# Rescheduling the in-place transposition of the kept panels and the Vector engine's norm steps in the second pass

A Trainium2 kernel in raw Bass, reviewed for correctness before it was run.

## The reference

~~~python
import numpy as np
import jax
import jax.numpy as jnp
def _softmax(x, axis=-1):
    return jax.nn.softmax(x, axis=axis)
def _gelu(x):
    return jax.nn.gelu(x, approximate=True)
def _silu(x):
    return jax.nn.silu(x)
def _sigmoid(x):
    return jax.nn.sigmoid(x)
def _layernorm(x, axis=-1, eps=1e-05):
    m = jnp.mean(x, axis=axis, keepdims=True)
    v = jnp.var(x, axis=axis, keepdims=True)
    return (x - m) / jnp.sqrt(v + eps)
def _scatter_add(tgt, idx, src, axis=0):
    return tgt.at[idx].add(src)
def _segment_sum(src, seg, n):
    return jax.ops.segment_sum(src, seg, n)
kernel_name = 'mk_adj_resnorm_d1_adj_r2_19b1af'
def setup_inputs(seed: int=0):
    np.random.seed(seed)
    _w = jnp.asarray
    def _rec_inputs():
        import jax
        import jax.numpy as jnp
        _gk = jax.random.key(seed)
        x = 0.0001732 + 1 * jax.random.normal(jax.random.fold_in(_gk, 1), (5120, 64), jnp.float32)
        _a = jax.random.bernoulli(jax.random.fold_in(_gk, 2), 0.00078125, (5120, 5120))
        _a = jnp.logical_or(_a, jnp.swapaxes(_a, -1, -2))
        _a = jnp.logical_or(_a, jnp.eye(5120, dtype=bool))
        _af = _a.astype(jnp.float32)
        _af = _af * jax.random.uniform(jax.random.fold_in(_gk, 3), (5120, 5120), jnp.float32, 0.05, 0.02)
        adj = _af
        return (x, adj)
    x, adj = _rec_inputs()
    def _L0_gnn_setup():
        import jax, jax.numpy as jnp
        import numpy as np
        N_USERS = 2048
        N_ITEMS = 3072
        EMB = 64
        LN_EPS = 1e-05
        key = jax.random.key(seed)
        ks = jax.random.split(key, 10)
        N = N_USERS + N_ITEMS
        ego = jax.random.normal(ks[0], (N, EMB), jnp.float32)
        adj = (jax.random.uniform(ks[1], (N, N), jnp.float32) < 0.01).astype(jnp.float32) * 0.02
        xav = float(np.sqrt(6.0 / (EMB + EMB)))
        W_u = jax.random.uniform(ks[2], (EMB, EMB), jnp.float32, -xav, xav)
        W_i = jax.random.uniform(ks[3], (EMB, EMB), jnp.float32, -xav, xav)
        diag_u = jax.random.uniform(ks[4], (N_USERS,), jnp.float32, 0.99, 1.01)
        diag_i = jax.random.uniform(ks[5], (N_ITEMS,), jnp.float32, 0.99, 1.01)
        par_u = jax.random.uniform(ks[6], (2,), jnp.float32, 0.0, 0.99)
        par_i = jax.random.uniform(ks[7], (2,), jnp.float32, 0.0, 0.99)
        ln_gamma = jnp.ones((EMB,), jnp.float32)
        ln_beta = jnp.zeros((EMB,), jnp.float32)
        return {'ego_embeddings': ego, 'adj': adj, 'W_u': W_u, 'diag_u': diag_u, 'par_u': par_u, 'W_i': W_i, 'diag_i': diag_i, 'par_i': par_i, 'ln_gamma': ln_gamma, 'ln_beta': ln_beta}
    _L0_gnn_all = _L0_gnn_setup()
    _L0_gnn_in = {k: v for k, v in _L0_gnn_all.items() if k in ('W_u', 'diag_u', 'par_u', 'W_i', 'diag_i', 'par_i', 'ln_gamma', 'ln_beta')}
    del _L0_gnn_all
    return {'x': x, 'adj': adj, 'L0_gnn_W_u': _L0_gnn_in['W_u'], 'L0_gnn_diag_u': _L0_gnn_in['diag_u'], 'L0_gnn_par_u': _L0_gnn_in['par_u'], 'L0_gnn_W_i': _L0_gnn_in['W_i'], 'L0_gnn_diag_i': _L0_gnn_in['diag_i'], 'L0_gnn_par_i': _L0_gnn_in['par_i'], 'L0_gnn_ln_gamma': _L0_gnn_in['ln_gamma'], 'L0_gnn_ln_beta': _L0_gnn_in['ln_beta']}
def reference(x, adj, L0_gnn_W_u, L0_gnn_diag_u, L0_gnn_par_u, L0_gnn_W_i, L0_gnn_diag_i, L0_gnn_par_i, L0_gnn_ln_gamma, L0_gnn_ln_beta):
    import jax
    import jax.numpy as jnp
    def _L0_gnn_ref(ego_embeddings, adj, W_u, diag_u, par_u, W_i, diag_i, par_i, ln_gamma, ln_beta):
        import jax, jax.numpy as jnp
        import numpy as np
        N_USERS = 2048
        N_ITEMS = 3072
        EMB = 64
        LN_EPS = 1e-05
        nu = diag_u.shape[0]
        res = ego_embeddings
        ego_u = ego_embeddings[:nu]
        ego_i = ego_embeddings[nu:]
        u = par_u[0] * par_u[1] * (diag_u[:, None] * ego_u @ W_u) + ego_u
        i = par_i[0] * par_i[1] * (diag_i[:, None] * ego_i @ W_i) + ego_i
        e = jnp.concatenate([u, i], axis=0)
        h = adj @ (adj.T @ e)
        mu = jnp.mean(h, axis=-1, keepdims=True)
        var = jnp.var(h, axis=-1, keepdims=True)
        out = (h - mu) * jax.lax.rsqrt(var + LN_EPS) * ln_gamma + ln_beta + res
        return out
    x = _layernorm(x + _L0_gnn_ref(x, adj, L0_gnn_W_u, L0_gnn_diag_u, L0_gnn_par_u, L0_gnn_W_i, L0_gnn_diag_i, L0_gnn_par_i, L0_gnn_ln_gamma, L0_gnn_ln_beta), axis=-1)
    return x
_drawn_inputs = setup_inputs
def setup_inputs(seed=0):
    import zlib
    import numpy as np
    out = dict(_drawn_inputs(seed))
    spreads = {'L0_gnn_ln_gamma': (1.0, 0.2), 'L0_gnn_ln_beta': (0.0, 0.1)}
    factors = {'L0_gnn_diag_u': 8.0, 'L0_gnn_W_i': 6.067, 'L0_gnn_diag_i': 8.0}
    for name, (base, spread) in spreads.items():
        noise = np.random.default_rng([zlib.crc32(name.encode()), seed]).standard_normal(out[name].shape)
        drawn = base * np.exp(spread * noise) if base else spread * noise
        out[name] = jnp.asarray(drawn.astype(out[name].dtype))
    for name, factor in factors.items():
        out[name] = (out[name] * factor).astype(out[name].dtype)
    return out
~~~

## The kernel before

This version passed the check below.

~~~python
from contextlib import ExitStack
import concourse.bass as bass
from concourse import mybir
F32 = mybir.dt.float32
ALU = mybir.AluOpType
ACT = mybir.ActivationFunctionType
P = 128
Q = 32
SLABS = 4
EPS = 1e-05
def gnn_layer(nc, x, adj, weights, diags, vectors, constants, n_users, out):
    N, D = x.shape
    NT = N // P
    NU = n_users // P
    KEPT = 8
    RINGED = NT - KEPT
    SLAB = N // SLABS
    BANKS = N // 2 // 512
    PIECE = N // BANKS
    GROUPS = SLAB // P
    PG = 2
    PIECES = GROUPS // PG
    ROWS = 256
    R = ROWS // Q
    NBLOCKS = N // ROWS
    TPB = ROWS // P
    NB = RINGED // TPB
    S = 3
    TW = 4 * ROWS
    BESIDE = ([(0, n) for n in range(7)], [(0, n) for n in range(7, 10)] + [(1, n) for n in range(4)],
              [(1, n) for n in range(4, 10)])
    ROUNDS = KEPT // 2
    TURNS = {3: range(0, 3), 4: range(3, 7), 5: range(7, 11), 6: range(11, 15), 7: range(15, 20)}
    EARLY = 2
    PP = 5
    AFTER = {0: (), 2: (0, 2), 3: (0, 2, 4), 4: (0, 1, 2, 4), 5: (0, 1, 2, 3, 4)}
    assert D == 64 and NB == 3 * ROUNDS + 4 and KEPT + (KEPT - EARLY) * PP == NT - 2
    with ExitStack() as ctx:
        def sb(name, shape):
            return ctx.enter_context(nc.sbuf_tensor(name, shape, F32))
        def sem(name):
            return ctx.enter_context(nc.semaphore(name))
        t_at = S * PG * P * R
        y_at = t_at + S * TW
        y_width = 2 * BANKS * 4 * D
        ring = sb("ring", [P, y_at + y_width])
        y_sb = ring[:, y_at:y_at + y_width]
        assert BANKS * PIECE <= t_at and t_at + BANKS * PIECE <= y_at + y_width
        yt_sb = [ring[:, t_at + k * 512:t_at + (k + 1) * 512] for k in range(BANKS)]
        kept = sb("kept", [P, KEPT * N])
        x_all = sb("x_all", [P, NT * D])
        const_sb = sb("const_sb", [P, P + D])
        ident = const_sb[:, 0:P]
        fold_sb = const_sb[:, P:P + D]
        vec_sb = sb("vec_sb", [P, 2 * D + 4])
        gamma_sb = vec_sb[:, 0:D]
        beta_sb = vec_sb[:, D:2 * D]
        par = vec_sb[:, 2 * D:2 * D + 4]
        small = sb("small", [P, (TPB + 1) * P + 2 * 512])
        ks_sb = small[:, 0:512]
        diag_sb = small[0:NBLOCKS, 0:ROWS]
        xd = small[:, 512:512 + P]
        xt = small[:, 512 + P:512 + 2 * P]
        e_sb = [small[:, 512 + 2 * P + s * D:512 + 2 * P + (s + 1) * D] for s in range(2)]
        ht_sb = small[:, 0:(TPB + 1) * P]
        kt_sb = [small[:, (TPB + 1) * P + s * 512:(TPB + 1) * P + (s + 1) * 512] for s in range(2)]
        wz = sb("wz", [P, 3 * D])
        w_sb = wz[:, 0:D]
        du = wz[:, D:D + NT]
        di = wz[:, D + NT:D + 2 * NT]
        cf = wz[:, D + 2 * NT:D + 3 * NT]
        assert D + 3 * NT <= 3 * D
        z_sb = [wz[:, r * D:(r + 1) * D] for r in range(3)]
        stat = sb("stat", [P, 43])
        par_prod = stat[:, 0:2]
        eps = stat[:, 39:40]
        ss = stat[:, 0:3]
        sd = stat[:, 3:6]
        rstd = stat[:, 6:9]
        bn = [stat[:, 9 + 6 * r:15 + 6 * r] for r in range(3)]
        mv = stat[:, 27:33]
        sd2 = stat[:, 33:36]
        rstd2 = stat[:, 36:39]
        shift = stat[:, 40:43]
        bank = [ctx.enter_context(nc.psum_tensor(f"bank{b}", [P, 512], F32)) for b in range(8)]
        xt_ps, e_ps = bank[5], bank[6]
        h_ps = [bank[0], bank[1], bank[2]]
        hk_ps = [bank[3], bank[4]]
        kt_ps = bank[7]
        hp_ps = bank[5]
        junk_ps = bank[6]
        yt_back = [bank[5], bank[6], bank[7], bank[0], bank[1]]
        vec_in = sem("vec_in")
        w_in = sem("w_in")
        diag_in = sem("diag_in")
        x_in = sem("x_in")
        x_rest_in = sem("x_rest_in")
        piece_in = [[sem(f"piece_in{s}_{k}") for k in range(BANKS)] for s in range(2)]
        kept_in = [sem(f"kept_in{s}") for s in range(KEPT)]
        zeroed = sem("zeroed")
        diag_t = sem("diag_t")
        factors = sem("factors")
        xd_ready = sem("xd_ready")
        xt_turned = sem("xt_turned")
        xt_ready = sem("xt_ready")
        xw_ready = sem("xw_ready")
        e_ready = sem("e_ready")
        x2_ready = sem("x2_ready")
        bank_done = sem("bank_done")
        yt_out_v = sem("yt_out_v")
        yt_out_a = sem("yt_out_a")
        y_turned = sem("y_turned")
        y_out_v = sem("y_out_v")
        y_out_a = sem("y_out_a")
        raw_in = [sem(f"raw_in{s}") for s in range(S)]
        t_ready = sem("t_ready")
        t_used = sem("t_used")
        ks_ready = sem("ks_ready")
        kt_turned = sem("kt_turned")
        kt_back = sem("kt_back")
        kt_ready = sem("kt_ready")
        kt_used = sem("kt_used")
        ht_ready = sem("ht_ready")
        hp_ready = sem("hp_ready")
        ss_ready = sem("ss_ready")
        sd_ready = sem("sd_ready")
        rstd_ready = sem("rstd_ready")
        z_scaled = sem("z_scaled")
        z_times_gamma = sem("z_times_gamma")
        z_ready = sem("z_ready")
        bn_ready = sem("bn_ready")
        mv_ready = sem("mv_ready")
        sd2_ready = sem("sd2_ready")
        rstd2_ready = sem("rstd2_ready")
        shift_ready = sem("shift_ready")
        out_ready = sem("out_ready")
        stored = sem("stored")
        block = ctx.enter_context(nc.Block())
        adj_panels = adj.rearrange("(b p s) c -> b s p c", p=P, s=TPB)
        x_blocks = x.rearrange("(b p s) d -> p b (s d)", p=P, s=TPB)
        out_blocks = out.rearrange("(b p s) d -> p b (s d)", p=P, s=TPB)
        x_by_block = x_all[:, :].rearrange("p (b c) -> p b c", b=NBLOCKS)
        adj_slabs = adj.rearrange("(b i r) (g c) -> b g i r c", i=Q, r=R, g=SLABS)
        def moving(piece, half):
            return piece.rearrange("p g (m h c) -> p h g m c", m=2, h=2)[:, half]
        def of_bank(panel, k):
            return panel.rearrange("p (g k c) -> p k g c", g=SLABS, k=BANKS)[:, k]
        def of_slabs(ap):
            return ap.rearrange("p (g a j) -> p g a j", g=SLABS, j=Q)
        def by_slab(ap):
            return ap.rearrange("p (a g j) -> p g a j", g=SLABS, j=Q)
        def slot(s, k):
            at = s * t_at + k * PIECE
            return ring[:, at:at + PIECE].rearrange("p (g c) -> p g c", g=SLABS)
        def kept_slot(s):
            return kept[:, s * N:(s + 1) * N]
        def y_of(group, u, half):
            at = ((2 * group + u) * 2 + half) * D
            return y_sb[:, at:at + D]
        def t_slot(n):
            return ring[:, t_at + (n % S) * TW:t_at + (n % S + 1) * TW]
        def x_tile(t):
            return x_all[:, bass.ds(t * D, D)]
        def raw_slot(piece):
            at = piece % S * PG * P * R
            return ring[:, at:at + PG * P * R]
        def groups_beside(p):
            if isinstance(p, int) and p < KEPT:
                return list(TURNS.get(p, []))
            if isinstance(p, int) and p >= NT - 2:
                return []
            first = EARLY * GROUPS - 2 * KEPT
            return [2 * p + first, 2 * p + (first + 1)]
        def rounds(eng, visit):
            def three(i):
                for u in range(3):
                    done = None if u == 1 or (u == 0 and is_at(i, 0)) else 2 * i + (0 if u == 2 else -1)
                    visit(i, u, [(2 * i + o, o, n) for o, n in BESIDE[u]], done)
            three(0)
            with eng.Fori(1, ROUNDS) as i:
                three(i)
            for b in range(3 * ROUNDS, NB):
                visit(b // 3, b % 3, [], KEPT - 1 if b == 3 * ROUNDS else None)
        def job_tiles(done):
            return TPB if done is None else TPB + 1
        def tile_of(b, r, done):
            return TPB * b + r if r < TPB else NT - KEPT + done
        def is_at(b, value):
            return isinstance(b, int) and b == value
        @block.sync
        def _(sp):
            def load_kept(s):
                t = NT - KEPT + s
                sp.dma_start(kept_slot(s), adj_panels[t // TPB, t % TPB]).then_inc(kept_in[s], 16)
            load_kept(0)
            sp.dma_start(x_by_block[:, NB:], x_blocks[:, NB:]).then_inc(x_in, 16)
            sp.dma_start(vec_sb[:, :], vectors.to_broadcast([P, 2 * D + 4])).then_inc(vec_in, 16)
            sp.dma_start(w_sb, weights).then_inc(w_in, 16)
            load_kept(1)
            load_kept(2)
            sp.dma_start(x_by_block[:, :NB], x_blocks[:, :NB]).then_inc(x_rest_in, 16)
            for s in range(3, KEPT):
                load_kept(s)
            for s in range(2):
                for k in range(BANKS):
                    sp.dma_start(slot(s, k), of_bank(adj_panels[0, s], k)).then_inc(piece_in[s][k], 16)
            with sp.Fori(1, RINGED // 2) as i:
                for s in range(2):
                    panel = adj_panels[bass.ds(i, 1), s].rearrange("b p c -> (b p) c")
                    for k in range(BANKS):
                        sp.wait_ge(bank_done, 2 * BANKS * i + (BANKS * (KEPT + s - 2) + k + 1))
                        sp.dma_start(slot(s, k), of_bank(panel, k)).then_inc(piece_in[s][k], 16)
            def load(i, u, beside, done):
                b = 3 * i + u
                for q in range(PIECES):
                    if is_at(b, 0) and q < S:
                        sp.wait_ge(bank_done, BANKS * (NT - 2) + min(PG * (q + 1), BANKS))
                    else:
                        sp.wait_ge(t_ready, b * GROUPS + PG * (q + 1 - S))
                    dst = raw_slot(PIECES * u + q)
                    for g in range(SLABS):
                        src = adj_slabs[bass.ds(b, 1), g, :, :, P * PG * q:P * PG * (q + 1)]
                        sp.dma_start(dst[Q * g:Q * (g + 1)].rearrange("i (r c) -> i r c", r=R),
                                     src.rearrange("b i r c -> (b i) r c")).then_inc(raw_in[(PIECES * u + q) % S], 16)
            rounds(sp, load)
        @block.gpsimd
        def _(pool):
            nc.gpsimd.memset(wz[:, D:D + 2 * NT], 0.0).then_inc(zeroed, 1)
            def norm_sum(b, done):
                tiles = job_tiles(done)
                pool.wait_ge(z_scaled, b + 1)
                z = wz[:, 0:tiles * D]
                nc.gpsimd.tensor_tensor(z.rearrange("p (t d) -> p t d", d=D), z.rearrange("p (t d) -> p t d", d=D),
                                        gamma_sb.rearrange("p (t d) -> p t d", t=1).to_broadcast([P, tiles, D]),
                                        ALU.mult).then_inc(z_times_gamma, 1)
                pool.wait_ge(z_times_gamma, b + 1)
                for r in range(tiles):
                    last = nc.gpsimd.tensor_tensor(z_sb[r], z_sb[r], x_tile(tile_of(b, r, done)), ALU.add)
                last.then_inc(z_ready, 1)
            def add(i, u, beside, done):
                b = 3 * i + u
                if not is_at(b, 0):
                    norm_sum(b - 1, done)
            rounds(pool, add)
            norm_sum(NB - 1, None)
        @block.scalar
        def _(act):
            act.dma_start(diag_sb, diags).then_inc(diag_in, 16)
            act.dma_start(const_sb[:, :], constants).then_inc(diag_in, 16)
            def turn_out(p):
                act.wait_ge(xt_turned, p + 1)
                if not is_at(p, 0):
                    act.wait_ge(xw_ready, p)
                nc.scalar.copy(xt, xt_ps[:, 0:P]).then_inc(xt_ready, 1)
            def kept_stage(k, n):
                if not (is_at(k, 0) and n == 0):
                    act.wait_ge(kt_turned, k * GROUPS + n)
                panel = kept[:, bass.ds(k * N, N)].rearrange("p (g n a j) -> p n g a j", g=SLABS, n=GROUPS, j=Q)
                nc.scalar.copy(by_slab(ks_sb), panel[:, n]).then_inc(ks_ready, 1)
            def kept_out(k, n):
                if not is_at(k, KEPT - 1):
                    kept_stage(k + (n + 1) // GROUPS, (n + 1) % GROUPS)
                elif n + 1 < GROUPS:
                    kept_stage(k, n + 1)
                else:
                    act.wait_ge(kt_turned, KEPT * GROUPS)
                panel = kept[:, bass.ds(k * N, N)].rearrange("p (a n c) -> p n a c", a=4, n=GROUPS)
                nc.scalar.copy(panel[:, n], kt_ps[:, :].rearrange("p (a c) -> p a c", a=4)).then_inc(kt_back, 1)
            turn_out(0)
            with act.Fori(1, min(TURNS) + 1) as p:
                turn_out(p)
            act.wait_ge(bank_done, BANKS * (EARLY + 1))
            kept_stage(0, 0)
            for p, turns in TURNS.items():
                for group in turns:
                    kept_out(group // GROUPS, group % GROUPS)
                    if group == turns[0]:
                        turn_out(p + 1)
            def turn_kept(k):
                for u in range(PP):
                    kept_out(k, 2 * u)
                    turn_out(PP * k + (KEPT - PP * EARLY + u + 1))
                    kept_out(k, 2 * u + 1)
            act.wait_ge(bank_done, BANKS * KEPT)
            with act.Fori(EARLY, KEPT - 1) as k:
                turn_kept(k)
            turn_kept(KEPT - 1)
            turn_out(NT - 1)
            for k in range(3, BANKS):
                act.wait_ge(bank_done, BANKS * (NT - 1) + k + 1)
                nc.scalar.copy(by_slab(yt_sb[k]), of_slabs(bank[k][:, :])).then_inc(yt_out_a, 1)
            for k in (1, 3):
                act.wait_ge(y_turned, k + 1)
                nc.scalar.copy(y_sb[:, k * 512:(k + 1) * 512], yt_back[k][:, :]).then_inc(y_out_a, 1)
            def kept_copy(k, n):
                if not (is_at(k, 0) and n < 2):
                    act.wait_ge(kt_used, k * GROUPS + n - 1)
                panel = kept[:, bass.ds(k * N, N)].rearrange("p (a n c) -> p n a c", a=4, n=GROUPS)
                nc.scalar.copy(kt_sb[n % 2].rearrange("p (a c) -> p a c", a=4), panel[:, n]).then_inc(kt_ready, 1)
            def norm_copy(b, u, done):
                act.wait_ge(t_used, (b + 1) * GROUPS)
                if done is not None:
                    act.wait_ge(kt_used, (done + 1) * GROUPS)
                if not is_at(b, 0):
                    act.wait_ge(hp_ready, b)
                if done is not None:
                    nc.scalar.copy(ht_sb[:, ROWS:ROWS + P], hk_ps[0 if u == 1 else 1][:, 0:P])
                nc.scalar.copy(ht_sb[:, 0:ROWS].rearrange("p (i r) -> p r i", r=R),
                               h_ps[u][:, 0:ROWS].rearrange("p (r i) -> p r i", r=R)).then_inc(ht_ready, 1)
            def norm_first(b, tiles):
                act.wait_ge(hp_ready, b + 1)
                if not is_at(b, 0):
                    act.wait_ge(rstd_ready, b)
                for r in range(tiles):
                    last = nc.scalar.activation(junk_ps[:, r * D:(r + 1) * D], hp_ps[:, r * D:(r + 1) * D],
                                                ACT.Square, accum_out=ss[:, r:r + 1])
                last.then_inc(ss_ready, 1)
                act.wait_ge(ss_ready, b + 1)
                nc.scalar.activation(sd[:, 0:tiles], ss[:, 0:tiles], ACT.Sqrt, bias=eps,
                                     scale=1.0 / D).then_inc(sd_ready, 1)
            def norm_scale(b, tiles):
                act.wait_ge(rstd_ready, b + 1)
                if not is_at(b, 0):
                    act.wait_ge(out_ready, b)
                for r in range(tiles):
                    last = nc.scalar.activation(z_sb[r], hp_ps[:, r * D:(r + 1) * D], ACT.Copy,
                                                scale=rstd[:, r:r + 1])
                last.then_inc(z_scaled, 1)
            def norm_second(b, tiles):
                act.wait_ge(mv_ready, b + 1)
                if not is_at(b, 0):
                    act.wait_ge(rstd2_ready, b)
                nc.scalar.activation(sd2[:, 0:tiles], mv[:, 1:2 * tiles:2], ACT.Sqrt,
                                     bias=eps).then_inc(sd2_ready, 1)
            def norm_last(b, done):
                act.wait_ge(shift_ready, b + 1)
                for r in range(job_tiles(done)):
                    last = nc.scalar.activation(x_tile(tile_of(b, r, done)), z_sb[r], ACT.Identity,
                                                bias=shift[:, r:r + 1], scale=rstd2[:, r:r + 1])
                last.then_inc(out_ready, 1)
            def store(b):
                act.wait_ge(out_ready, b + 1)
                act.dma_start(out_blocks[:, bass.ds(b, 1)], x_by_block[:, bass.ds(b, 1)]).then_inc(stored, 16)
                if is_at(b, 3 * ROUNDS - 1):
                    act.dma_start(out_blocks[:, NB:], x_by_block[:, NB:]).then_inc(stored, 16)
            def evacuate(i, u, beside, done):
                b = 3 * i + u
                steps = {}
                if not is_at(b, 0):
                    tiles = job_tiles(done)
                    steps = {0: lambda: norm_copy(b - 1, (u - 1) % 3, done),
                             1: lambda: norm_first(b - 1, tiles),
                             3: lambda: norm_scale(b - 1, tiles),
                             5: lambda: norm_second(b - 1, tiles),
                             6: lambda: (norm_last(b - 1, done), store(b - 1))}
                for j in range(7):
                    for k, _odd, n in beside[j:j + 1]:
                        kept_copy(k, n)
                    if j in steps:
                        steps[j]()
            act.wait_ge(kt_back, KEPT * GROUPS)
            rounds(act, evacuate)
            norm_copy(NB - 1, (NB - 1) % 3, None)
            norm_first(NB - 1, TPB)
            norm_scale(NB - 1, TPB)
            norm_second(NB - 1, TPB)
            norm_last(NB - 1, None)
            store(NB - 1)
            act.wait_ge(stored, 16 * (NB + 1))
        @block.vector
        def _(dve):
            nc.vector.memset(eps, EPS).then_inc(factors, 1)
            dve.wait_ge(vec_in, 16)
            dve.wait_ge(zeroed, 1)
            nc.vector.tensor_tensor(par_prod, par[:, 0:4:2], par[:, 1:4:2], ALU.mult).then_inc(factors, 1)
            dve.wait_ge(factors, 2)
            nc.vector.tensor_copy(cf[:, 0:NU], par_prod[:, 0:1].to_broadcast([P, NU]))
            nc.vector.tensor_copy(cf[:, NU:NT], par_prod[:, 1:2].to_broadcast([P, NT - NU]))
            dve.wait_ge(diag_t, 1)
            diag_ps = xt_ps[:, 0:NT].rearrange("p (s b) -> p b s", s=TPB)
            nc.vector.tensor_copy(du[:, 0:NU].rearrange("p (b s) -> p b s", s=TPB), diag_ps[:, 0:NU // TPB])
            nc.vector.tensor_copy(di[:, NU:NT].rearrange("p (b s) -> p b s", s=TPB),
                                  diag_ps[:, NU // TPB:]).then_inc(factors, 1)
            dve.wait_ge(factors, 3)
            dve.wait_ge(x_in, 16)
            def embed(p, t, s):
                if not is_at(p, 0):
                    dve.wait_ge(xt_turned, p)
                nc.vector.tensor_scalar(xd[:, 0:D], x_tile(t), du[:, bass.ds(t, 1)], None, ALU.mult)
                nc.vector.tensor_scalar(xd[:, D:2 * D], x_tile(t), di[:, bass.ds(t, 1)], None,
                                        ALU.mult).then_inc(xd_ready, 1)
                dve.wait_ge(xw_ready, p + 1)
                if not (isinstance(p, int) and p < 2):
                    dve.wait_ge(bank_done, BANKS * p - BANKS)
                nc.vector.scalar_tensor_tensor(out=e_sb[s], in0=e_ps[:, 0:D], scalar=cf[:, bass.ds(t, 1)],
                                               in1=x_tile(t), op0=ALU.mult, op1=ALU.add).then_inc(e_ready, 1)
                dve.wait_ge(e_ready, p + 1)
                nc.vector.scalar_tensor_tensor(out=x_tile(t), in0=x_tile(t), scalar=2.0, in1=beta_sb,
                                               op0=ALU.mult, op1=ALU.add).then_inc(x2_ready, 1)
            for p in range(KEPT):
                embed(p, NT - KEPT + p, p % 2)
            dve.wait_ge(x_rest_in, 16)
            with dve.Fori(0, RINGED // 2) as i:
                for s in range(2):
                    embed(2 * i + (KEPT + s), 2 * i + s, s)
            for k in range(3):
                dve.wait_ge(bank_done, BANKS * (NT - 1) + k + 1)
                nc.vector.tensor_copy(by_slab(yt_sb[k]), of_slabs(bank[k][:, :])).then_inc(yt_out_v, 1)
            dve.wait_ge(bank_done, BANKS * NT)
            for k in (0, 2, 4):
                dve.wait_ge(y_turned, k + 1)
                nc.vector.tensor_copy(y_sb[:, k * 512:(k + 1) * 512], yt_back[k][:, :]).then_inc(y_out_v, 1)
            def norm_first(b, tiles):
                dve.wait_ge(sd_ready, b + 1)
                nc.vector.reciprocal(rstd[:, 0:tiles], sd[:, 0:tiles]).then_inc(rstd_ready, 1)
            def norm_stats(b, tiles):
                dve.wait_ge(z_ready, b + 1)
                for r in range(tiles):
                    last = nc.vector.bn_stats(bn[r], z_sb[r])
                last.then_inc(bn_ready, 1)
            def norm_mean(tiles):
                for r in range(tiles):
                    last = nc.vector.bn_aggr(mv[:, 2 * r:2 * r + 2], bn[r])
                last.then_inc(mv_ready, 1)
            def norm_second(b, tiles):
                dve.wait_ge(sd2_ready, b + 1)
                nc.vector.reciprocal(rstd2[:, 0:tiles], sd2[:, 0:tiles]).then_inc(rstd2_ready, 1)
                dve.wait_ge(rstd2_ready, b + 1)
                nc.vector.scalar_tensor_tensor(out=shift[:, 0:tiles], in0=mv[:, 0:2 * tiles:2], scalar=-1.0,
                                               in1=rstd2[:, 0:tiles], op0=ALU.mult, op1=ALU.mult
                                               ).then_inc(shift_ready, 1)
            def turn(i, u, beside, done):
                b = 3 * i + u
                first, stats, mean, second = (5, 7, 8, 9) if beside else (4, 6, 7, 8)
                tiles = job_tiles(done)
                for n in range(GROUPS):
                    piece = PIECES * u + n // PG
                    if n % PG == 0:
                        turns = PIECES * i + (piece // S + 1)
                        dve.wait_ge(raw_in[piece % S], 16 * SLABS * turns)
                    if not (is_at(b, 0) and n < S):
                        dve.wait_ge(t_used, b * GROUPS + n - S + 1)
                    if not is_at(b, 0) and n == mean:
                        dve.wait_ge(bn_ready, b)
                    raw = raw_slot(piece).rearrange("p (r w a c) -> p w a r c", r=R, w=PG, c=Q)
                    turned = t_slot(GROUPS * u + n).rearrange("p (a r c) -> p a r c", a=4, r=R)
                    nc.vector.transpose(turned, raw[:, n % PG]).then_inc(t_ready, 1)
                    if not is_at(b, 0):
                        if n == first:
                            norm_first(b - 1, tiles)
                        if n == stats:
                            norm_stats(b - 1, tiles)
                        if n == mean:
                            norm_mean(tiles)
                        if n == second:
                            norm_second(b - 1, tiles)
            dve.wait_ge(y_turned, BANKS)
            rounds(dve, turn)
            norm_first(NB - 1, TPB)
            norm_stats(NB - 1, TPB)
            dve.wait_ge(bn_ready, NB)
            norm_mean(TPB)
            norm_second(NB - 1, TPB)
        @block.tensor
        def _(pe):
            pe.wait_ge(diag_in, 32)
            for s in range(TPB):
                tr = pe.transpose(xt_ps[:, s * NBLOCKS:(s + 1) * NBLOCKS], diag_sb[:, s:ROWS:TPB],
                                  ident[0:NBLOCKS, 0:NBLOCKS])
            tr.then_inc(diag_t, 1)
            def turn_x(p):
                pe.wait_ge(xd_ready, p + 1)
                if not is_at(p, 0):
                    pe.wait_ge(xt_ready, p)
                pe.transpose(xt_ps[:, 0:P], xd, ident).then_inc(xt_turned, 1)
            def embed(p):
                pe.wait_ge(xt_ready, p + 1)
                if not is_at(p, 0):
                    pe.wait_ge(e_ready, p)
                pe.matmul(e_ps[:, 0:D], xt, w_sb, start=True, stop=True).then_inc(xw_ready, 1)
            def kept_turn(group):
                pe.wait_ge(ks_ready, group + 1)
                if not is_at(group, 0):
                    pe.wait_ge(kt_back, group)
                for a in range(4):
                    tr = pe.transpose(kt_ps[:, a * P:(a + 1) * P], ks_sb[:, a * P:(a + 1) * P], ident)
                tr.then_inc(kt_turned, 1)
            def multiply(p, pieces, s, landed=None, last=False):
                pe.wait_ge(e_ready, p + 1)
                turns = groups_beside(p)
                for k in range(BANKS):
                    if landed is not None:
                        pe.wait_ge(piece_in[s][k], landed)
                    for half in range(2):
                        mm = pe.matmul(bank[k][D * half:D * (half + 1), :], e_sb[s], moving(pieces[k], half),
                                       start=is_at(p, 0), stop=last)
                    mm.then_inc(bank_done, 1)
                    if k == 1 and not last:
                        turn_x(p + 1)
                    if k == 3 and not last:
                        embed(p + 1)
                    if k in AFTER[len(turns)]:
                        kept_turn(turns[AFTER[len(turns)].index(k)])
            turn_x(0)
            pe.wait_ge(w_in, 16)
            embed(0)
            for p in range(KEPT):
                pe.wait_ge(kept_in[p], 16)
                multiply(p, [of_bank(kept_slot(p), k) for k in range(BANKS)], p % 2)
            def two_panels(i):
                for s in range(2):
                    multiply(2 * i + (KEPT + s), [slot(s, k) for k in range(BANKS)], s, 16 * (i + 1),
                             last=is_at(i, RINGED // 2 - 1) and s == 1)
            with pe.Fori(0, RINGED // 2 - 1) as i:
                two_panels(i)
            two_panels(RINGED // 2 - 1)
            for k in range(BANKS):
                if k < 3:
                    pe.wait_ge(yt_out_v, k + 1)
                else:
                    pe.wait_ge(yt_out_a, k - 2)
                if k == 2:
                    pe.wait_ge(kt_back, KEPT * GROUPS)
                for a in range(4):
                    tr = pe.transpose(yt_back[k][:, a * P:(a + 1) * P], yt_sb[k][:, a * P:(a + 1) * P], ident)
                tr.then_inc(y_turned, 1)
            def group(b, u, n):
                pe.wait_ge(t_ready, b * GROUPS + n + 1)
                for v in range(2):
                    for half in range(2):
                        at = (2 * half + v) * ROWS
                        mm = pe.matmul(h_ps[u][D * half:D * (half + 1), 0:ROWS], y_of(n, v, half),
                                       t_slot(GROUPS * u + n)[:, at:at + ROWS], start=(n == 0 and v == 0),
                                       stop=(n == GROUPS - 1 and v == 1))
                mm.then_inc(t_used, 1)
            def kept_group(b, k, odd, n):
                pe.wait_ge(kt_ready, k * GROUPS + n + 1)
                if n == 0 and not (isinstance(b, int) and b < 3):
                    pe.wait_ge(ht_ready, b - 1)
                for v in range(2):
                    for half in range(2):
                        at = (2 * half + v) * P
                        mm = pe.matmul(hk_ps[odd][D * half:D * (half + 1), 0:P], y_of(n, v, half),
                                       kt_sb[n % 2][:, at:at + P], start=(n == 0 and v == 0),
                                       stop=(n == GROUPS - 1 and v == 1))
                mm.then_inc(kt_used, 1)
            def norm_fold(b, done):
                pe.wait_ge(ht_ready, b + 1)
                if not is_at(b, 0):
                    pe.wait_ge(z_scaled, b)
                tiles = [slice(r, ROWS, TPB) for r in range(TPB)]
                if done is not None:
                    tiles.append(slice(ROWS, ROWS + P))
                for r, rows in enumerate(tiles):
                    mm = pe.matmul(hp_ps[:, r * D:(r + 1) * D], ht_sb[:, rows], fold_sb, start=True, stop=True)
                mm.then_inc(hp_ready, 1)
            def product(i, u, beside, done):
                b = 3 * i + u
                if not (isinstance(b, int) and b < 3):
                    pe.wait_ge(ht_ready, b - 2)
                behind = {0: (), 6: (1, 3, 4, 6, 7, 9), 7: (1, 2, 4, 5, 7, 8, 9)}[len(beside)]
                for n in range(GROUPS):
                    group(b, u, n)
                    if n == 1 and not is_at(b, 0):
                        norm_fold(b - 1, done)
                    if n in behind:
                        kept_group(b, *beside[behind.index(n)])
            pe.wait_ge(y_out_v, 3)
            pe.wait_ge(y_out_a, 2)
            rounds(pe, product)
            norm_fold(NB - 1, None)
_INS = ['x', 'adj', 'L0_gnn_W_u', 'L0_gnn_diag_u', 'L0_gnn_par_u', 'L0_gnn_W_i', 'L0_gnn_diag_i',
        'L0_gnn_par_i', 'L0_gnn_ln_gamma', 'L0_gnn_ln_beta']
def kernel(**inputs):
    import numpy as _np
    import concourse.bacc as _bacc
    from concourse import mybir as _mybir
    from concourse.bass_utils import run_bass_kernel_spmd as _run
    nc = _bacc.Bacc("TRN2", target_bir_lowering=False, num_devices=1, dynamic_dma_scratch_size=64)
    d = {name.removeprefix('L0_gnn_'): _np.asarray(inputs[name]) for name in _INS}
    features = d['x'].shape[1]
    given = {
        'x': d['x'], 'adj': d['adj'],
        'weights': _np.concatenate([d['W_u'], d['W_i']]),
        'diags': _np.concatenate([d['diag_u'], d['diag_i']]).reshape(-1, 256),
        'vectors': _np.concatenate([d['ln_gamma'], d['ln_beta'], d['par_u'], d['par_i']])[None],
        'constants': _np.concatenate([_np.eye(128, dtype=_np.float32),
                                      _np.tile(_np.eye(features, dtype=_np.float32) - _np.float32(1.0 / features),
                                               (2, 1))], axis=1),
    }
    arrays, args = {}, []
    for name, a in given.items():
        a = _np.ascontiguousarray(a)
        arrays[f"in_{name}_dram"] = a
        args.append(nc.dram_tensor(f"in_{name}_dram", a.shape, _mybir.dt.from_np(a.dtype), kind="ExternalInput").ap())
    args.append(d['diag_u'].shape[0])
    args.append(nc.dram_tensor("out_0_dram", d['x'].shape, _mybir.dt.float32, kind="ExternalOutput").ap())
    gnn_layer(nc, *args)
    r = _run(nc, [arrays], core_ids=[0])
    return r.results[0]["out_0_dram"]
~~~

## The change

The change evens out the work that runs beside the first pass. The in-place turning of kept panels 0 and 1 now starts beside panel 1 and takes two or three groups per panel, where it used to start at panel 3 with up to five. ScalarE waits for `bank_done` panel by panel, so a kept panel is overwritten only after its products are finished. In the second pass, the last row block moves the previous block's norm steps behind its own transposes, so that TensorE gets its last operands sooner.

~~~diff
--- before.py
+++ after.py
@@ -29,12 +29,12 @@
     TW = 4 * ROWS
     BESIDE = ([(0, n) for n in range(7)], [(0, n) for n in range(7, 10)] + [(1, n) for n in range(4)],
               [(1, n) for n in range(4, 10)])
     ROUNDS = KEPT // 2
-    TURNS = {3: range(0, 3), 4: range(3, 7), 5: range(7, 11), 6: range(11, 15), 7: range(15, 20)}
+    TURNS = {1: range(0, 2), **{p: range(3 * p - 4, 3 * p - 1) for p in range(2, KEPT)}}
     EARLY = 2
     PP = 5
-    AFTER = {0: (), 2: (0, 2), 3: (0, 2, 4), 4: (0, 1, 2, 4), 5: (0, 1, 2, 3, 4)}
+    AFTER = {0: (), 2: (0, 2), 3: (0, 2, 4)}
     assert D == 64 and NB == 3 * ROUNDS + 4 and KEPT + (KEPT - EARLY) * PP == NT - 2
     with ExitStack() as ctx:
         def sb(name, shape):
             return ctx.enter_context(nc.sbuf_tensor(name, shape, F32))
@@ -265,14 +265,14 @@
                 else:
                     act.wait_ge(kt_turned, KEPT * GROUPS)
                 panel = kept[:, bass.ds(k * N, N)].rearrange("p (a n c) -> p n a c", a=4, n=GROUPS)
                 nc.scalar.copy(panel[:, n], kt_ps[:, :].rearrange("p (a c) -> p a c", a=4)).then_inc(kt_back, 1)
-            turn_out(0)
-            with act.Fori(1, min(TURNS) + 1) as p:
+            for p in range(min(TURNS) + 1):
                 turn_out(p)
-            act.wait_ge(bank_done, BANKS * (EARLY + 1))
+            act.wait_ge(kept_in[0], 16)
             kept_stage(0, 0)
             for p, turns in TURNS.items():
+                act.wait_ge(bank_done, BANKS * p)
                 for group in turns:
                     kept_out(group // GROUPS, group % GROUPS)
                     if group == turns[0]:
                         turn_out(p + 1)
@@ -431,8 +431,10 @@
                                                ).then_inc(shift_ready, 1)
             def turn(i, u, beside, done):
                 b = 3 * i + u
                 first, stats, mean, second = (5, 7, 8, 9) if beside else (4, 6, 7, 8)
+                if is_at(b, NB - 1):
+                    first, stats, mean, second = 5, 9, 9, 9
                 tiles = job_tiles(done)
                 for n in range(GROUPS):
                     piece = PIECES * u + n // PG
                     if n % PG == 0:
~~~

## The check

The check is the build for the chip, then a run in the instruction-level simulator with its race detector on. The run must end, and the outputs must be finite and agree with the reference within bounds. The ways it can end:

A. it passes
B. a data race: two accesses to the same memory (SBUF, PSUM or DRAM) that nothing orders, a PSUM bank conflict among them
C. a semaphore race: a wait that different increments can meet, or an increment or clear that is not ordered with a wait and can change what the wait sees
D. deadlock or hang: instructions wait on each other for ever, whether the build finds the cycle, the simulator stops, or the run times out
E. NaN or inf turns up in an output or on the way
F. wrong values: finite, but they differ from the reference by more than the check allows
G. a read of memory that was never written or still holds another tile's data, or an access out of bounds
H. the build refuses the kernel: no space, an operand or instruction that the hardware rules do not allow, or a check of the builder such as low-precision accumulation
I. the chip stops the program with an error

## The review, before the run

Constants: NT=40, KEPT=8, BANKS=5, GROUPS=10, NB=16, EARLY=2.

**Kept-panel schedule**
- `TURNS` becomes {1: 0–1, 2: 2–4, 3: 5–7, …, 7: 17–19}. That is 20 groups without a gap, equal to EARLY·GROUPS. `groups_beside(8)` still starts at 20. `AFTER` needs only lengths 0, 2 and 3, so dropping keys 4 and 5 is safe.
- **Panel overwrite.** `kept_out` for group 0 writes panel 0 after `act.wait_ge(bank_done, BANKS * p)` with p=1. That is 5, so `multiply(0)` has finished. Panel 1 is first written at group 10, under p=4 (bank_done ≥ 20, 10 needed). Safe.
- **Early read.** `kept_stage(0, 0)` reads panel 0 after `act.wait_ge(kept_in[0], 16)`. One DMA increments that semaphore, and TensorE only reads the panel meanwhile. Panels 1 and 2 are staged behind bank_done ≥ 20 and ≥ 35, and TensorE had by then waited for their loads.
- **`ks_sb` over `diag_sb`.** They share `small[0:20, 0:256]`, and the write is now earlier. ScalarE has already passed `turn_out(0)`; its `xt_turned` follows `xd_ready`, which follows `diag_t`. The diag transposes are therefore done.
- **`ks_sb` and `kt_ps` reuse.** Staging group g waits for kt_turned ≥ g, and the transpose of g waits for kt_back ≥ g. Unchanged and consistent.
- **Cycle check, p=2.** TensorE runs turn 2, `turn_x(3)`, turn 3, `embed(3)`, turn 4. ScalarE runs `kept_out(2)`, `turn_out(3)`, `kept_out(3)`, `kept_out(4)`. Each wait is met by an earlier step on the other side, and the bank_done 15 wait needs only bank 4's product. For p=1, `turn_out(2)` gives `xt_ready` 3 before `embed(2)` needs it. No cycle here.
- `turn_out` runs 0, 1, then 2 to 8, and `turn_kept(2)` continues at 9. No count is lost.

**Vector norm steps in the last block (least trust)**
- `rounds` visits b=12..15 with Python integers. At b=15, i=5 and u=0, so `is_at(b, NB - 1)` is true and `first, stats, mean, second = 5, 9, 9, 9`.
- The order within one n matters. Before the transpose comes `if not is_at(b, 0) and n == mean: dve.wait_ge(bn_ready, b)`. After the transpose come `if n == stats: norm_stats(...)` and `if n == mean: norm_mean(...)`.
- `bn_ready` is incremented only by `norm_stats`, once per call. Before n=9 of block 15, it has run for blocks 0..13, so `bn_ready` is 14.
- At n=9 DVE waits for `bn_ready` ≥ 15. The increment to 15 comes from `norm_stats(14)`, which sits after that wait in the same in-order stream. No other engine increments it.
- Both older tuples keep stats one below mean (7/8 and 6/7), so the statistics are issued one iteration before the wait. Setting both to 9 breaks that.
- Consequence: DVE never issues transpose 9 of block 15 and `t_ready` stays at 159. TensorE's `group(15, 0, 9)` waits for 160. ScalarE's `norm_second(14)` waits for `mv_ready` 15, and Pool's `norm_sum(15)` waits for `z_scaled` 16. Everything stops, with the last blocks not stored.
- The `first = 5` part is sound: `sd_ready` 15 needs only `norm_fold(14)`, issued after group 1 of block 15.

**Rest**
- Shapes, access patterns, PSUM bank use and arithmetic are untouched. No new operand form appears, so a build refusal is unlikely unless it is for the self-wait itself.
- The first-pass edits add no unordered access that could be reported before the stop.

Chances: A 2%, B 2%, C 1%, D 92%, E 0.5%, F 1%, G 0.5%, H 0.5%, I 0.5%.
Forecast: D.

## The result

The version deadlocked.

~~~text
DeadlockException: Deadlock detected!
simulate(): machine quiescent with 36 timeline(s) still parked — deadlock:
  core 0 I-1700: parked on SemWait { wait: SyncWait { sync_type: semaphore, id: 157, ant_name: Some("mv_ready"), wait_mode: sem_ge_imm, wait_value: Some(15), wait_reg: None }, receive_overhead_ns: 4 }
  core 0 I-2356: parked on SemWait { wait: SyncWait { sync_type: semaphore, id: 156, ant_name: Some("bn_ready"), wait_mode: sem_ge_imm, wait_value: Some(15), wait_reg: None }, receive_overhead_ns: 7 }
  core 0 I-2358: parked on DeviceAcquire { device: Engine { engine: DVE, component: WAIT_STAGE }, role: OTHER, parts: DeviceParts { mask: 65535, mode: 0 } }
  core 0 I-2359: parked on DeviceAcquire { device: Engine { engine: DVE, component: WAIT_STAGE }, role: OTHER, parts: DeviceParts { mask: 65535, mode: 0 } }
  core 0 I-2360: parked on DeviceAcquire { device: Engine { engine: DVE, component: WAIT_STAGE }, role: OTHER, parts: DeviceParts { mask: 65535, mode: 0 } }
  core 0 I-2361: parked on DeviceAcquire { device: Engine { engine: DVE, component: WAIT_STAGE }, role: OTHER, parts: DeviceParts { mask: 65535, mode: 0 } }
  core 0 I-2363: parked on DeviceAcquire { device: Engine { engine: DVE, component: WAIT_STAGE }, role: OTHER, parts: DeviceParts { mask: 65535, mode: 0 } }
  core 0 I-2365: parked on DeviceAcquire { device: Engine { engine: DVE, component: WAIT_STAGE }, role: OTHER, parts: DeviceParts { mask: 65535, mode: 0 } }
  core 0 I-2367: parked on DeviceAcquire { device: Engine { engine: DVE, component: WAIT_STAGE }, role: OTHER, parts: DeviceParts { mask: 65535, mode: 0 } }
  core 0 I-2369: parked on DeviceAcquire { device: Engine { engine: DVE, component: WAIT_STAGE }, role: OTHER, parts: DeviceParts { mask: 65535, mode: 0 } }
  core 0 I-2375: parked on DeviceAcquire { device: Engine { engine: DVE, component: ISSUE_QUEUE }, role: OTHER, parts: DeviceParts { mask: 65535, mode: 0 } }
  core 0 I-3697: parked on DeviceAcquire { device: Engine { engine: PE, component: WAIT_STAGE }, role: OTHER, parts: DeviceParts { mask: 65535, mode: 0 } }
  core 0 I-3697: parked on SemWait { wait: SyncWait { sync_type: semaphore, id: 141, ant_name: Some("t_ready"), wait_mode: sem_ge_imm, wait_value: Some(160), wait_reg: None }, receive_overhead_ns: 29 }
  core 0 I-3698: parked on DeviceAcquire { device: Engine { engine: PE, component: WAIT_STAGE }, role: OTHER, parts: DeviceParts { mask: 65535, mode: 0 } }
  core 0 I-3699: parked on DeviceAcquire { device: Engine { engine: PE, component: WAI
~~~

## The repair

A later version passed the same check. Against the failing version:

~~~diff
--- before.py
+++ after.py
@@ -429,11 +429,16 @@
                 nc.vector.scalar_tensor_tensor(out=shift[:, 0:tiles], in0=mv[:, 0:2 * tiles:2], scalar=-1.0,
                                                in1=rstd2[:, 0:tiles], op0=ALU.mult, op1=ALU.mult
                                                ).then_inc(shift_ready, 1)
+            def norm_rest(b, tiles):
+                norm_stats(b, tiles)
+                dve.wait_ge(bn_ready, b + 1)
+                norm_mean(tiles)
+                norm_second(b, tiles)
             def turn(i, u, beside, done):
                 b = 3 * i + u
                 first, stats, mean, second = (5, 7, 8, 9) if beside else (4, 6, 7, 8)
                 if is_at(b, NB - 1):
-                    first, stats, mean, second = 5, 9, 9, 9
+                    first, stats, mean, second = 5, None, None, None
                 tiles = job_tiles(done)
                 for n in range(GROUPS):
                     piece = PIECES * u + n // PG
@@ -456,13 +461,12 @@
                             norm_mean(tiles)
                         if n == second:
                             norm_second(b - 1, tiles)
+                if is_at(b, NB - 1):
+                    norm_rest(b - 1, tiles)
             dve.wait_ge(y_turned, BANKS)
             rounds(dve, turn)
             norm_first(NB - 1, TPB)
-            norm_stats(NB - 1, TPB)
-            dve.wait_ge(bn_ready, NB)
-            norm_mean(TPB)
-            norm_second(NB - 1, TPB)
+            norm_rest(NB - 1, TPB)
         @block.tensor
         def _(pe):
             pe.wait_ge(diag_in, 32)
~~~

## Which parts matter

Each of these was run through the same check:

- only the part of the repair at lines 432 to 432 (from `def turn(i, u, beside, done):`) of the failing version: deadlocked, as before
- only the part of the repair at lines 436 to 436 (from `first, stats, mean, second = 5, 9, 9, 9`) of the failing version: deadlocked, as before
- the repair without its part at lines 436 to 436 (from `first, stats, mean, second = 5, 9, 9, 9`) of the failing version: deadlocked, as before
- the repair without its part at lines 459 to 459 (from `dve.wait_ge(y_turned, BANKS)`) of the failing version: deadlocked, as before
- the repair without its part at lines 462 to 465 (from `norm_stats(NB - 1, TPB)`) of the failing version: passed the check

## Why

**The fault.** The changed tuple `first, stats, mean, second = 5, 9, 9, 9` applies when `is_at(b, NB - 1)` holds, which is the visit b = 15 of `turn`. It puts the statistics and the wait for them in the same iteration of n. That iteration has a fixed code order on VectorE:

1. `if not is_at(b, 0) and n == mean:` followed by `dve.wait_ge(bn_ready, b)`.
2. The transpose, `nc.vector.transpose(turned, raw[:, n % PG]).then_inc(t_ready, 1)`.
3. `if n == stats:` followed by `norm_stats(b - 1, tiles)`.
4. `if n == mean:` followed by `norm_mean(tiles)`.

With stats and mean both 9, the wait stands before the only instructions that can satisfy it.

**The arithmetic.** `bn_ready` rises by one per call of `norm_stats`, and visit b calls it for block b - 1. Visits 1 to 14 cover blocks 0 to 13, so the count is 14. At b = 15, n = 9 VectorE waits for 15. The fifteenth increment belongs to `norm_stats(14)`, later in the same stream. This is the tool's `bn_ready` entry with value 15.

The rest follows from that wait:

- **TensorE.** Transpose 9 of block 15 stands behind the wait, so `t_ready` stays at 159. `group(15, 0, 9)` waits for 15·10 + 9 + 1 = 160, the `t_ready` entry.
- **ScalarE.** `norm_second(14)` waits for `mv_ready` 15. Its producer, `norm_mean`, also stands behind the VectorE wait. This is the `mv_ready` entry.
- **VectorE.** The entries parked on its WAIT_STAGE and ISSUE_QUEUE are instructions queued behind that wait.

The older tuples (5, 7, 8, 9) and (4, 6, 7, 8) keep stats one iteration before mean, so the statistics precede the wait.

**The repair.** Three parts work together:

- The tuple becomes `5, None, None, None`, so the wait inside the loop no longer fires at b = 15.
- `norm_rest` gives the order statistics, wait, mean, second.
- `norm_rest(b - 1, tiles)` is called once after the ten transposes.

`norm_stats(14)` now raises `bn_ready` to 15 before the wait for 15. This cures the fault: the dependency is still enforced, with its producer in front of it.

**What the part runs decide.**

- Without the tuple change the repair still deadlocked, since the self-wait remains.
- The tuple change alone also deadlocked. By the code, nobody then does block 14's statistics before VectorE reaches `norm_first(NB - 1, TPB)`, which waits for `sd_ready` 16. On ScalarE, `norm_second(14)` stands before `norm_first(15)`, the source of that increment, and waits for `mv_ready` 15. The two engines wait for each other.
- The repair without the call after the loop deadlocked. The code gives the same cycle.
- The definition alone deadlocked, because nothing calls it and the self-wait remains.
- The repair without its edit of the closing lines passed. Those lines only restate the same four steps through `norm_rest`.

The first-pass edits (`TURNS`, `AFTER`, the `bank_done` waits) are untouched by the repair, and the repaired version passed. They have no part in this failure.

**Not settled.** The tool's list is cut off, so where Pool and the sync engine were parked is not shown. The messages of the part runs are not shown beyond "as before", so their cycles are read from the code. Keeping the in-loop form with stats = 8 and mean = 9 would also put the producer first; that is not run.

## On a chip

It would hang on a chip too, because the increment that the wait needs stands after it in one in-order VectorE stream. The Trainium skill's TensorE page calls the VectorE queue strict FIFO, and its page on debugging hangs lists unsatisfiable semaphore waits as a cause of kernel hangs; no chip run is shown.

## The review in hindsight

The review was right, and for the right reason. The deciding step was to write out the order inside one n: the `bn_ready` wait before the transpose, `norm_stats` after it. It then counted `bn_ready` at 14 against a wait for 15.

Comparing with the two older tuples, where stats is one below mean, showed which property the new tuple broke. The review's downstream predictions of `t_ready` stuck at 159 against 160 and ScalarE waiting for `mv_ready` 15 both match the tool's list. Its prediction about Pool lies beyond the part that is printed.

It also closed the larger first-pass edit with numbers, such as panel 0's overwrite behind `bank_done` 5 and panel 1's behind 20. The repaired version kept those edits and passed. No real flaw shows in the review.

## What to carry to other kernels

When a change moves steps between slots of an unrolled schedule, write out the order inside one slot, because a wait at the top of a slot cannot be met by a producer that the same engine issues at the bottom of that slot. For each wait whose increments come from the same engine, check that the increment stands earlier in that engine's stream, and count the semaphore at the special-cased trip. When steps are removed from a slot, confirm that they are still issued before the next wait that depends on them: removing the bad slots alone still deadlocked here.
